# A change to a kernel

A Trainium2 kernel in raw Bass. Each change is traced through the code before it is run; then its result is given, and at the end why.

## The inputs

From the reference program:

~~~python
kernel_name = 'mk_prb_d4_jaxref_r8_53f7dc'
~~~

The reference program's inputs, by name, type and shape:

~~~text
L0_attn_x: float32 [2, 1024, 256]
L0_attn_W_in: float32 [1024, 256]
L0_attn_conv_w: float32 [512, 1, 4]
L0_attn_conv_b: float32 [512]
L0_attn_W_out: float32 [256, 512]
L0_attn_W_mlp1: float32 [1024, 256]
L0_attn_W_mlp2: float32 [256, 1024]
L0_ffn_base_w: float32 [256, 256]
L0_ffn_base_b: float32 [256]
L0_ffn_router_w: float32 [8, 256]
L0_ffn_router_b: float32 [8]
L0_ffn_lora_A: float32 [8, 256, 16]
L0_ffn_lora_B: float32 [8, 16, 256]
L1_attn_w_dq: float32 [192, 256]
L1_attn_w_uq: float32 [256, 192]
L1_attn_w_dkv: float32 [64, 256]
L1_attn_w_ukv: float32 [512, 64]
L1_attn_w_out: float32 [256, 256]
L1_ffn_lut: float32 [16]
L1_ffn_gate_idx: int32 [688, 256]
L1_ffn_up_idx: int32 [688, 256]
L1_ffn_down_idx: int32 [256, 688]
L2_attn_w_qkv: float32 [768, 256]
L2_attn_w_proj: float32 [256, 256]
L2_attn_b_proj: float32 [256]
L2_ffn_router_w: float32 [8, 256]
L2_ffn_w1: float32 [1024, 256]
L2_ffn_b1: float32 [1024]
L2_ffn_w2: float32 [256, 1024]
L2_ffn_b2: float32 [256]
L3_attn_q_w: float32 [256, 256]
L3_attn_k_w: float32 [256, 256]
L3_attn_v_w: float32 [256, 256]
L3_attn_g_w: float32 [256, 256]
L3_attn_out_w: float32 [256, 256]
L3_attn_fc1_w: float32 [256, 1024]
L3_attn_fc1_b: float32 [1024]
L3_attn_fc2_w: float32 [1024, 256]
L3_attn_fc2_b: float32 [256]
L3_attn_retn_norm_w: float32 [256]
L3_attn_final_norm_w: float32 [256]
L3_ffn_w_gate_up: float32 [2048, 256]
L3_ffn_w_proj: float32 [256, 1024]
~~~

## The kernel

This version passes the check below. Parts that the changes do not touch are left out, as marked.

~~~python
from contextlib import ExitStack
import concourse.bass as bass
from concourse import mybir
F32 = mybir.dt.float32
F32R = mybir.dt.float32r
BF16 = mybir.dt.bfloat16
U32 = mybir.dt.uint32
ALU = mybir.AluOpType
ACT = mybir.ActivationFunctionType
AX = mybir.AxisListType
P = 128
BATCH, SEQ, DIM = 2, 1024, 256
TOKENS = BATCH * SEQ
TILES = TOKENS // P
CHUNK = 512
CHUNKS = TOKENS // CHUNK
TPC = CHUNK // P
# ... lines 18 to 20 left out
class Signal:
    def __init__(self, sem, per, by=1):
        self.sem, self.per, self.by = sem, per, by
    def at(self, turn, k=None):
        value = self.by * (self.per * turn + (self.per if k is None else k))
        return max(value, 0) if isinstance(value, int) else value
def f32(ap):
    return ap[:].bitcast(F32)
class Split:
    def __init__(self, hi, lo):
        self.hi, self.lo = hi, lo
# ... lines 32 to 34 left out
    pe.matmul(out, stationary.hi, moving.hi, start=start, stop=False, skip_group_check=shared)
    pe.matmul(out, stationary.hi, moving.lo, start=False, stop=False, skip_group_check=shared)
    return pe.matmul(out, stationary.lo, moving.hi, start=False, stop=stop, skip_group_check=shared)
def build_layer0(nc, g, ins):
    DI, MLP, R, TAPS = 512, 1024, 16, 4
    NI, NM = DI // P, MLP // P
    HALO = TAPS - 1
    ER = EXPERTS * R
    sems, x, ident, bank = g.sems, g.x, g.ident, g.bank
    LAYER = "l0_"
    def sig(name, per, by=1):
        return Signal(sems(LAYER + name), per, by)
    sb = g.pool.alloc
# ... lines 48 to 65 left out
    xp = sb("xp", [P, NI, HALO + CHUNK], F32)
    conv = sb("conv", [P, NI, CHUNK], F32)
    zs = sb("zs", [P, NI, CHUNK], F32)
    yT = g.pool.split("yT", [P, NI, CHUNK])
# ... lines 70 to 84 left out
    g.stage = g.pool.borrowed("stage", [P, SLOTS, STAGE], F32)
    hid = g.pool.split("hidden", [P, NM, CHUNK])
    weights = g.Weights(LAYER, [
        ("in", w_in, ins["L0_attn_W_in"]), ("ra", w_ra, ins["L0_router_loraA"]),
# ... lines 89 to 94 stand in the diff
    normed = sig("normed", TPC)
# ... lines 96 to 99 left out
    fm_full = sig("fm_full", 2 * NI + NM)
    fm_act = sig("fm_act", 2 * NI + NM)
    fm_dve = sig("fm_dve", NM)
    halo_done = sig("halo", 1)
    conv_done = sig("conv_done", TAPS * NI)
    sx_done = sig("sx_done", NI)
    y_done = sig("y_done", NI)
    y_hi = sig("y_hi", NI)
    y_lo = sig("y_lo", NI)
# ... lines 109 to 124 left out
    TM = [bank[6], bank[7]]
# ... lines 126 to 136 stand in the diff
                pe.wait_ge(tr_free.sem, tr_free.at(c, k - 1))
# ... lines 138 to 148 left out
            def wait_fm_free(eng, n):
                c, k = divmod(n, fm_full.per)
                if k < 2 * NI:
                    eng.wait_ge(fm_act.sem, fm_act.at(c, k + 1))
                else:
                    eng.wait_ge(fm_dve.sem, fm_dve.at(c, k - 2 * NI + 1))
            for c in range(CHUNKS):
# ... lines 156 to 158 left out
                weights.ready(pe, "in")
                for j in range(2 * NI):
# ... lines 161 to 215 left out
        def scalar(act):
            def high(c, k, dst):
                act.wait_ge(tr_full.sem, tr_full.at(c, k + 1))
                act.activation(dst, TR[(7 * c + k) % 2][:], ACT.Copy).then_inc(tr_hi.sem, 1)
            def middle(c, p):
                act.wait_ge(mid_full.sem, mid_full.at(c, p + 1))
                both = MID[:, 0:272].rearrange("p (q n) -> p q n", q=2)
                act.activation(mid[:, 2 * p:2 * p + 2, :], both[:, :, 0:ER], ACT.Copy)
                act.activation(lg[:, 2 * p:2 * p + 2, :], both[:, :, ER:ER + EXPERTS], ACT.Copy).then_inc(mid_act.sem, 1)
            def convolved(c, j):
                act.wait_ge(conv_done.sem, conv_done.at(c, TAPS * (j + 1)))
                act.activation(conv[:, j, :], conv[:, j, :], ACT.Silu).then_inc(sx_done.sem, 1)
# ... lines 228 to 233 stand in the diff
                for f in range(KD):
                    high(c, H_T + f, hT.hi[:, f, :])
                if c:
                    act.wait_ge(conv_done.sem, conv_done.at(c - 1))
# ... lines 238 to 243 stand in the diff
                        act.activation(xp[:, j, HALO:], FM[n % 3][:], ACT.Copy).then_inc(fm_act.sem, 1)
                        if j < KD:
                            high(c, XN_T + j, xnT.hi[:, j, :])
                    else:
                        act.activation(zs[:, j - NI, :], FM[n % 3][:], ACT.Silu).then_inc(fm_act.sem, 1)
                        if j > NI:
                            if j == 2 * NI - 1:
                                middle(c, 0)
                            convolved(c, j - NI - 1)
                        if j > NI + 1:
                            y_high(c, j - NI - 2)
                convolved(c, NI - 1)
                y_high(c, NI - 2)
                y_high(c, NI - 1)
                middle(c, 1)
                high(c, MID_T, midT.hi[:, :])
                for f in range(KD):
                    high(c, H2_T + f, h2T.hi[:, f, :])
                for j in range(NM):
                    k = 2 * NI + j
                    act.wait_ge(fm_full.sem, fm_full.at(c, k + 1))
                    act.activation(hid.hi[:, j, :], FM[(fm_full.per * c + k) % 3][:], ACT.Relu).then_inc(fm_act.sem, 1)
        def vector(dve):
            dve.wait_ge(g.x_in.sem, g.x_in.at(0))
            def low(c, k, dst):
                dve.wait_ge(tr_hi.sem, tr_hi.at(c, k + 1))
# ... lines 270 to 275 stand in the diff
                for t in range(TPC):
                    dve.wait_ge(moments.sem, moments.at(c, t + 1))
                    dve.bn_aggr(mv[:, t, :], stats[:, t, :]).then_inc(moments.sem, 1)
            def normalise(c):
# ... lines 280 to 282 left out
                for t in range(TPC):
                    dve.tensor_scalar(xn[:, t, :], x[:, c * TPC + t, :], mv[:, t, 0:1], sc[:, 1, t:t + 1],
                                      ALU.subtract, ALU.mult).then_inc(normed.sem, 1)
# ... lines 286 to 289 left out
            def gated(c, j):
                dve.wait_ge(sx_done.sem, sx_done.at(c, j + 1))
                dve.wait_ge(fm_act.sem, fm_act.at(c, NI + j + 1))
# ... lines 293 to 299 stand in the diff
                    low(c, H_T + f, hT[:, f, :])
# ... lines 301 to 304 left out
                for f in range(KD):
                    low(c, XN_T + f, xnT[:, f, :])
                dve.wait_ge(halo_done.sem, halo_done.at(c))
                for j in range(NI):
# ... lines 309 to 311 left out
                    for tap in range(1, TAPS):
                        dve.wait_ge(conv_done.sem, conv_done.at(c, TAPS * j + tap))
# ... lines 314 to 322 stand in the diff
                                      router_b[:].unsqueeze(1).to_broadcast([P, 2, EXPERTS]),
# ... lines 324 to 335 left out
                raised(dve.tensor_tensor(gs[:, 0, :], top[:, :, 1], top[:, :, 0], ALU.subtract))
# ... lines 337 to 379 left out
                for j in range(NM):
# ... lines 381 to 384 left out
                    dve.scalar_tensor_tensor(out=hid.lo[:, j, :], in0=FM[(fm_full.per * c + k) % 3][:], scalar=0.0,
                                             in1=f32(hid.hi[:, j, :]), op0=ALU.max, op1=ALU.subtract)\
# ... lines 387 to 393 left out
        def gpsimd(pool):
            def scale(c):
# ... lines 396 to 407 left out
# ... lines 408 to 414 stand in the diff
                    if c:
                        pool.wait_ge(tm_full.sem, tm_full.at(c - 1))
                    pool.tensor_tensor(yT.lo[:, j, :], conv[:, j, :], f32(yT.hi[:, j, :]), ALU.subtract)\
# ... lines 418 to 447 left out
class Norm:
# ... lines 449 to 473 left out
    def normalise(self, dve, c):
        dve.wait_ge(self.scales.sem, self.scales.at(c))
        for t in range(TPC):
            dve.tensor_scalar(self.xn[:, t, :], self.g.x[:, c * TPC + t, :], self.mv[:, t, 0:1],
                              self.sc[:, 1, t:t + 1], ALU.subtract, ALU.mult).then_inc(self.normed.sem, 1)
def build_layer1(nc, g, ins):
    HEADS, HD, QC, KVC, INTER, LUT = 16, 16, 192, 64, 688, 16
    QH = QC // 2
    NF = -(-INTER // P)
    REST = INTER - (NF - 1) * P
# ... lines 484 to 489 left out
    sb, split = g.pool.alloc, g.pool.split
    def sig(name, per, by=1):
        return Signal(g.sems("l1_" + name), per, by)
# ... lines 493 to 510 left out
    TABLE, DOWN = KD * INTER, NF * DIM
# ... lines 512 to 514 left out
    def borrower(stack):
        return lambda name, shape, dtype=F32R: stack.enter_context(nc.sbuf_tensor(g.pool.prefix + name, shape, dtype))
    with ExitStack() as s:
        borrow = borrower(s)
        g.stage = borrow("stage", [P, SLOTS, stage_width], F32)
# ... lines 520 to 544 left out
    weights = g.Weights("l1_", [
# ... lines 546 to 617 left out
    class Programs:
# ... lines 619 to 657 left out
        def tensor(pe):
# ... lines 659 to 668 left out
            def look_up(n):
                pe.wait_ge(ghost_lo.sem, ghost_lo.at(n - 1))
                for i in range(LUT):
                    pe.wait_ge(mask_full.sem, mask_full.at(n, i + 1))
                    for b in range(GB):
                        width = min(CHUNK, TABLE - b * CHUNK)
# ... lines 675 to 679 left out
            def project(c):
# ... lines 681 to 717 left out
                for j in range(NF):
                    width = P if j < NF - 1 else REST
# ... lines 720 to 727 left out
                for p in range(2):
                    pe.wait_ge(tm_free.sem, tm_free.at(c, 2))
                    for t in (2 * p, 2 * p + 1):
                        for j in range(NF):
                            width = P if j < NF - 1 else REST
# ... lines 733 to 740 left out
            def maximum_scores(G, u):
# ... lines 742 to 749 left out
                for half in range(-(-keys // CHUNK)):
                    n = min(CHUNK, keys - half * CHUNK)
                    last = keys <= (half + 1) * CHUNK
# ... lines 753 to 838 left out
        def scalar(act):
            def high(c, u, n, dst, src):
                act.wait_ge(fm_full.sem, fm_full.at(c, u + 1))
                act.activation(dst, src, ACT.Copy).then_inc(fm_act.sem, 1)
            def project(c):
                for f in range(KD):
# ... lines 845 to 847 left out
                    act.activation(xnT.hi[:, f, :], TR[f][:], ACT.Copy).then_inc(tr_hi.sem, 1)
# ... lines 849 to 861 left out
                if c == 0:
                    for n, (dst, _) in enumerate(ghosts):
                        act.wait_ge(mask_used.sem, mask_used.at(n))
                        for b in range(GB):
                            cols = slice(b * CHUNK, min((b + 1) * CHUNK, TABLE))
                            act.activation(dst.hi[:].rearrange("p a b -> p (a b)")[:, cols],
                                           GHOST[b][:, 0:cols.stop - cols.start], ACT.Copy).then_inc(ghost_hi.sem, 1)
# ... lines 869 to 871 left out
                def hidden_high(j):
                    width = P if j < NF - 1 else REST
                    act.wait_ge(fm_dve.sem, fm_dve.at(c, NPROJ + j + 1))
                    act.activation(hid.hi[0:width, j, :], hf[0:width, j % 2, :], ACT.Copy).then_inc(h_hi.sem, 1)
                for j in range(NF):
                    width = P if j < NF - 1 else REST
# ... lines 878 to 885 left out
            def attend(b):
                G0 = GROUPS * b
                for G in range(G0, G0 + GROUPS):
                    for s in range(STEPS + 1):
# ... lines 890 to 897 left out
                        if s in (TPC, STEPS):
# ... lines 899 to 902 left out
                            act.activation(ot[:, Q, :], OT[:], ACT.Copy).then_inc(ot_free.sem, 1)
                for t in range(QT):
                    for f in range(KD):
                        n = KD * t + f
                        act.wait_ge(aT_full.sem, aT_full.at(b, n + 1))
# ... lines 908 to 913 stand in the diff
                attend(b)
        def vector(dve):
            dve.tensor_copy(ident16[:], ident[:]).then_inc(prep.sem, 1)
            dve.tensor_copy(masks[:], g.masks[:]).then_inc(prep.sem, 1)
# ... lines 918 to 924 stand in the diff
                    .then_inc(diag_done.sem, 1)
            for i in range(LUT):
                dve.wait_ge(diag_done.sem, diag_done.at(0, i + 1))
                dve.scalar_tensor_tensor(out=diag.lo[:, i, :], in0=ident[:], scalar=lut[:, i:i + 1],
                                         in1=f32(diag.hi)[:, i, :], op0=ALU.mult, op1=ALU.subtract)\
# ... lines 930 to 954 left out
            def project(c):
# ... lines 956 to 973 left out
                for j in range(NF):
                    width = P if j < NF - 1 else REST
# ... lines 976 to 982 left out
                    dve.tensor_tensor(hf[0:width, j % 2, :], FM[(fm_full.per * c + u) % 3][0:width, :],
                                      sg[0:width, j % 2, :], ALU.mult).then_inc(fm_dve.sem, 1)
# ... lines 985 to 989 left out
            def attend(b):
# ... lines 991 to 1016 left out
                for t in range(QT):
                    for f in range(KD):
                        n = KD * t + f
                        dve.wait_ge(aT_hi.sem, aT_hi.at(b, n + 1))
                        dve.tensor_tensor(aT.lo[:, t % 2, f, :], ST[(KD * QT * b + n) % 3][:, 0:P],
                                          f32(aT.hi[:, t % 2, f, :]), ALU.subtract).then_inc(aT_lo.sem, 1)
# ... lines 1023 to 1025 left out
            for b in range(BATCH):
                project(2 * b)
                project(2 * b + 1)
# ... lines 1029 to 1035 stand in the diff
                    a = pool.tensor_copy(table[:], picked[:, 0, :])
# ... lines 1037 to 1041 left out
            pool.tensor_tensor(w_down.lo[:].rearrange("p a b -> p (a b)"), table[:],
                               f32(w_down.hi).rearrange("p a b -> p (a b)"), ALU.subtract).then_inc(down_lo.sem, 1)
            def stack(G):
                grp = G % GROUPS
                pool.wait_ge(st_full.sem, st_full.at(G - 2))
                for i in range(GROUP):
                    tile, at = head_place(GROUP * grp + i)
                    pair, e = divmod(i, 2)
                    for r, src in enumerate((k.hi, k.hi, k.lo)):
# ... lines 1051 to 1053 left out
            for c in range(CHUNKS):
                if c + 1 < CHUNKS:
# ... lines 1056 to 1063 left out
                for j in range(NF):
                    width = P if j < NF - 1 else REST
                    pool.wait_ge(h_hi.sem, h_hi.at(c, j + 1))
                    pool.tensor_tensor(hid.lo[0:width, j, :], hf[0:width, j % 2, :], f32(hid.hi[0:width, j, :]),
                                       ALU.subtract).then_inc(h_lo.sem, 1)
# ... lines 1069 to 1072 left out
def build_layer2(nc, g, ins):
    HEADS, HD, MLP, TOP, CAPACITY = 8, 32, 1024, 2, 64
# ... lines 1075 to 1077 left out
    NM = MLP // P
    QT = SEQ // P
    x, ident, bank = g.x, g.ident, g.bank
    sb, split = g.pool.alloc, g.pool.split
    def sig(name, per, by=1):
        return Signal(g.sems("l2_" + name), per, by)
# ... lines 1084 to 1103 left out
    ix = sb("top_index", [P, TILES, 8], U32)
# ... lines 1105 to 1111 stand in the diff
        hf = borrow("hidden_f", [P, 2, CHUNK], F32)
# ... lines 1113 to 1117 left out
    v_flat = Split(*(part[:].rearrange("p t h w -> p t (h w)") for part in (v.hi, v.lo)))
# ... lines 1119 to 1122 left out
    oT = split("oT", [P, 2, KD, P])
# ... lines 1124 to 1129 stand in the diff
    tr_hi = sig("tr_hi", KD)
# ... lines 1131 to 1165 left out
    class Programs:
# ... lines 1167 to 1173 left out
        def tensor(pe):
# ... lines 1175 to 1267 left out
            for b in range(BATCH):
                project(2 * b)
                project(2 * b + 1)
                if b == 0:
                    weights.ready(pe, "2")
                attend(b)
            count(0)
            pe.wait_ge(res_free.sem, res_free.at(1))
            pe.wait_ge(o_done.sem, o_done.at(1))
            for c in range(CHUNKS):
                mlp(c)
        def scalar(act):
            def project(c):
                chunk = slice(c * CHUNK, (c + 1) * CHUNK)
                part = slice((c % 2) * CHUNK, (c % 2 + 1) * CHUNK)
                for f in range(KD):
                    act.wait_ge(tr_full.sem, tr_full.at(c, f + 1))
                    act.activation(xnT.hi[:, f, chunk], TR[f][:], ACT.Copy).then_inc(tr_hi.sem, 1)
# ... lines 1286 to 1288 left out
                for t in range(TPC):
# ... lines 1290 to 1292 left out
                    act.activation(v.hi[:, T, :, 0:HD], TM[t % 2][:, DIM:].rearrange("p (h d) -> p h d", h=HEADS),
                                   ACT.Copy).then_inc(kv_act.sem, 1)
            def attend(b):
                act.wait_ge(vk_masked.sem, vk_masked.at(b))
                act.activation(vk.hi[:], vkf[:], ACT.Copy).then_inc(vk_hi.sem, 1)
                for t in range(QT):
                    act.wait_ge(oT_full.sem, oT_full.at(b, t + 1))
# ... lines 1300 to 1308 stand in the diff
            act.wait_ge(consts_in.sem, consts_in.at(0))
            for c in range(CHUNKS):
# ... lines 1311 to 1315 left out
        def vector(dve):
            norm.moments_of(dve, 0)
            norm.normalise(dve, 0)
# ... lines 1319 to 1327 stand in the diff
                chunk = slice(c * CHUNK, (c + 1) * CHUNK)
                part = slice((c % 2) * CHUNK, (c % 2 + 1) * CHUNK)
                for f in range(KD):
                    dve.wait_ge(tr_hi.sem, tr_hi.at(c, f + 1))
                    dve.tensor_tensor(xnT.lo[:, f, chunk], TR[f][:], f32(xnT.hi[:, f, chunk]), ALU.subtract)\
                        .then_inc(tr_free.sem, 1)
                if c + 1 < CHUNKS:
                    norm.moments_of(dve, c + 1)
                for f in range(KD):
                    dve.wait_ge(q_act.sem, q_act.at(c, f + 1))
                    dve.scalar_tensor_tensor(out=q.lo[:, f, part], in0=FM[f][:], scalar=0.0, in1=f32(q.hi[:, f, part]),
                                             op0=ALU.max, op1=ALU.subtract).then_inc(q_dve.sem, 1)
                if c + 1 < CHUNKS:
                    dve.wait_ge(tr_full.sem, tr_full.at(c))
                    norm.normalise(dve, c + 1)
                for t in range(TPC):
                    T = (c % 2) * TPC + t
                    dve.wait_ge(kv_act.sem, kv_act.at(c, t + 1))
                    dve.scalar_tensor_tensor(out=k.lo[:, T, :], in0=TM[t % 2][:, 0:DIM], scalar=0.0,
                                             in1=f32(k.hi[:, T, :]), op0=ALU.max, op1=ALU.subtract)
                    dve.tensor_tensor(v.lo[:, T, :, 0:HD], TM[t % 2][:, DIM:].rearrange("p (h d) -> p h d", h=HEADS),
                                      f32(v.hi[:, T, :, 0:HD]), ALU.subtract).then_inc(kv_dve.sem, 1)
# ... lines 1350 to 1352 left out
            def attend(b):
# ... lines 1354 to 1358 left out
                dve.tensor_tensor(vk.lo[:], vkf[:], f32(vk.hi[:]), ALU.subtract).then_inc(vk_lo.sem, 1)
                for t in range(QT + 2):
# ... lines 1361 to 1372 left out
                    if 1 <= t <= QT:
                        r = t - 1
                        dve.wait_ge(oT_hi.sem, oT_hi.at(b, r + 1))
                        dve.tensor_tensor(oT.lo[:, r % 2, :, :], TR[r % 2][:, 0:DIM].rearrange("p (f n) -> p f n", f=KD),
                                          f32(oT.hi[:, r % 2, :, :]), ALU.subtract).then_inc(oT_lo.sem, 1)
# ... lines 1378 to 1388 left out
            def top_two():
                dve.wait_ge(lg_done.sem, lg_done.at(CHUNKS - 1))
# ... lines 1391 to 1396 left out
                dve.tensor_tensor(ed[:, :, 0:EXPERTS], lg[:], top[:, :, 0:1].to_broadcast([P, TILES, EXPERTS]),
                                  ALU.subtract).then_inc(route_ed.sem, 1)
# ... lines 1399 to 1406 left out
            def token_scales():
# ... lines 1408 to 1422 left out
                dve.wait_ge(route.sem, route.at(0, k))
# ... lines 1424 to 1432 stand in the diff
            def hidden_high(c, j):
                dve.wait_ge(fm_free.sem, fm_free.at(c, j + 1))
                dve.tensor_copy(hid.hi[:, j, :], hf[:, j % 2, :]).then_inc(h_hi.sem, 1)
            for c in range(CHUNKS):
# ... lines 1437 to 1440 left out
                for p in range(2):
# ... lines 1442 to 1446 left out
                    for i in range(2):
                        T = c * TPC + 2 * p + i
                        dve.scalar_tensor_tensor(out=x[:, T, :], in0=tmp[:, i, :], scalar=scale[:, T:T + 1],
# ... lines 1450 to 1456 stand in the diff
# ... lines 1457 to 1461 left out
            for c in range(CHUNKS):
                for j in range(NM):
                    pool.wait_ge(h_hi.sem, h_hi.at(c, j + 1))
                    pool.tensor_tensor(hid.lo[:, j, :], hf[:, j % 2, :], f32(hid.hi[:, j, :]), ALU.subtract)\
                        .then_inc(h_lo.sem, 1)
    return Programs
def build_layer3(nc, g, ins):
    HEADS, HD, MLP, HID, GROUP = 16, 16, 1024, 1024, 64
# ... lines 1470 to 1472 left out
    NM, NH = MLP // P, HID // P
    QT = SEQ // P
    x, ident, bank = g.x, g.ident, g.bank
    sb, split = g.pool.alloc, g.pool.split
    def sig(name, per, by=1):
        return Signal(g.sems("l3_" + name), per, by)
# ... lines 1479 to 1510 left out
    g.stage = g.pool.borrowed("stage", [P, SLOTS, STAGE], F32)
    PIECE = 2 * DIM * 2
    with ExitStack() as s:
        def borrow(name, shape, dtype):
            return s.enter_context(nc.sbuf_tensor(g.pool.prefix + name, shape, dtype))
# ... lines 1516 to 1548 left out
    weights = g.Weights("l3_", [
        ("qkvg", w_qkvg, ins["L3_w_qkvg"]), ("o", w_o, ins["L3_w_out"]), ("1", w_1, ins["L3_w_fc1"]),
        ("2", w_2, ins["L3_w_fc2"])])
    GU_TILES, D_TILES = 2 * HID // P, KD
    pieces = [("gu", n) for n in range(GU_TILES * DIM // PIECE)] + [("d", n) for n in range(D_TILES * HID // PIECE)]
# ... lines 1554 to 1607 left out
    H_T, XN_T, TILE_T, H2_T = 0, 2, 4, 4 + 3 * TPC
# ... lines 1609 to 1621 left out
    class Programs:
# ... lines 1623 to 1633 left out
        def tensor(pe):
# ... lines 1635 to 1644 left out
            pe.wait_ge(t_out.sem, t_out.at(len(pieces) - 1))
            weights.ready(pe, "2")
            pe.wait_ge(prep.sem, prep.at(0))
            def transpose_tiles(c, k, src, f, ready):
                pe.wait_ge(ready.sem, ready.at(c))
# ... lines 1650 to 1664 left out
            def gate_up(c, j):
                for up in range(2):
                    fm_wait(c, 2 * j + up)
                    cols = slice(up * HID + j * P, up * HID + (j + 1) * P)
                    for f in range(KD):
                        for part in (xnT.hi, xnT.lo):
                            m = pe.matmul(fm(c, 2 * j + up)[:], w_gu[:, f, cols], part[:, f, :],
                                          start=f == 0 and part is xnT.hi, stop=f == KD - 1 and part is xnT.lo)
                    m.then_inc(fm_full.sem, 1)
            def retention(c, t):
                T = c * TPC + t
                tok = slice(t * P, (t + 1) * P)
                k = TILE_T + 3 * t
# ... lines 1678 to 1686 left out
                m.then_inc(vg_full.sem, 1)
                for j in hid_pair(T, t)[:1]:
                    gate_up(c, j)
                if t:
                    retention_result(c, t - 1)
                pe.wait_ge(rk_done.sem, rk_done.at(T))
                pe.wait_ge(tr_free.sem, tr_free.at(c, k - 1))
                for b in range(4):
                    m = pe.transpose(tr(c, k)[:, b * P:(b + 1) * P], rk[:, b * P:(b + 1) * P], ident[:])
                m.then_inc(tr_full.sem, 1)
                pe.wait_ge(kd_done.sem, kd_done.at(T))
                pe.wait_ge(vg_used.sem, vg_used.at(T))
                for f in range(KD):
                    m = pe.matmul(BB[:, f * HPB * VW:(f + 1) * HPB * VW], kd[:, f * P:(f + 1) * P],
# ... lines 1701 to 1729 left out
                pe.wait_ge(tr_free.sem, tr_free.at(c, k))
                for b in range(4):
                    m = pe.transpose(tr(c, k + 1)[:, b * P:(b + 1) * P], oT[:, b * P:(b + 1) * P], ident[:])
                m.then_inc(tr_full.sem, 1)
            def retention_result(c, t):
                T = c * TPC + t
                k = TILE_T + 3 * t
                pe.wait_ge(y_done.sem, y_done.at(T))
                pe.wait_ge(tr_free.sem, tr_free.at(c, k + 1))
                for f in range(KD):
                    m = pe.transpose(tr(c, k + 2)[:, f * P:(f + 1) * P], y[:, f * P:(f + 1) * P], ident[:])
                m.then_inc(tr_full.sem, 1)
                pe.wait_ge(tr_free.sem, tr_free.at(c, k + 3))
                pe.wait_ge(at_used.sem, at_used.at(T))
                for f in range(KD):
                    m = product(pe, AT[0][:, 0:DIM], yT[:, f, :], w_o[:, f, :], start=f == 0, stop=f == KD - 1)
                m.then_inc(xo_full.sem, 1)
            for c in range(CHUNKS):
# ... lines 1748 to 1761 left out
                for p in range(2):
                    for t in (2 * p, 2 * p + 1):
                        for j in range(NH):
                            for part in (hid.hi, hid.lo):
                                m = pe.matmul((BA, BB)[p][:, (t % 2) * DIM:(t % 2 + 1) * DIM],
                                              part[:, j, t * P:(t + 1) * P], w_d[:, j, :],
                                              start=j == 0 and part is hid.hi, stop=j == NH - 1 and part is hid.lo)
                    m.then_inc(tm_full.sem, 1)
                    if p == 0:
                        retention_result(c, TPC - 1)
                for f in range(KD):
                    transpose_tiles(c, H2_T + f, h, f, h2_done)
                pe.wait_ge(tr_free.sem, tr_free.at(c))
# ... lines 1775 to 1789 left out
        def scalar(act):
            def magnitudes(n):
                act.wait_ge(raw_in[n % 2].sem, raw_in[n % 2].at(n // 2))
                act.wait_ge(t_dve.sem, t_dve.at(n - 2))
                act.activation(w16[:, n % 2, :], raw[:, n % 2, :], ACT.Copy).then_inc(t_w16.sem, 1)
# ... lines 1795 to 1797 left out
            for n, (kind, i) in enumerate(pieces):
                if n == 0:
                    magnitudes(0)
                if n + 1 < len(pieces):
                    magnitudes(n + 1)
                for half in range(2):
                    act.wait_ge(t_full.sem, t_full.at(n, half + 1))
                    bank16 = FM[half].bitcast(BF16)[:, 0:4 * P]
                    if kind == "gu":
                        r = 4 * i + 2 * half
                        act.activation(w_gu[:, :, r * P:(r + 2) * P].rearrange("p f (r n) -> p r f n", r=2),
                                       bank16.rearrange("p (r f n) -> p r f n", r=2, f=KD), ACT.Copy).then_inc(t_out.sem, 1)
                    else:
# ... lines 1811 to 1817 stand in the diff
                act.wait_ge(fm_dve.sem, fm_dve.at(c, j))
                act.activation(sg[:], fm(c, 2 * j)[:], ACT.Silu).then_inc(fm_act.sem, 1)
                act.wait_ge(fm_dve.sem, fm_dve.at(c, j + 1))
                act.activation(hid.hi[:, j, :], hf[:, j % 2, :], ACT.Copy).then_inc(h_hi.sem, 1)
                act.wait_ge(sqs_done.sem, sqs_done.at(c, j))
                act.activation(sq[:], hf[:, j % 2, :], ACT.Square).then_inc(sq_done.sem, 1)
            def high(c, k, dst, width, scale=1.0):
                act.wait_ge(tr_full.sem, tr_full.at(c, k + 1))
                act.activation(dst, width, ACT.Copy, scale=scale).then_inc(tr_act.sem, 1)
            def result_high(c, t):
                k = TILE_T + 3 * t
                act.wait_ge(xo_full.sem, xo_full.at(c * TPC + t - 1))
                high(c, k + 2, yT.hi[:], tr(c, k + 2)[:, 0:DIM].rearrange("p (f n) -> p f n", f=KD))
            for c in range(CHUNKS):
                if c:
                    act.wait_ge(tm_full.sem, tm_full.at(c - 1))
                for f in range(KD):
                    high(c, H_T + f, hT.hi[:, f, :], tr(c, H_T + f)[:], norm1[:, f:f + 1])
                for f in range(KD):
                    high(c, XN_T + f, xnT.hi[:, f, :], tr(c, XN_T + f)[:])
                for t in range(TPC):
                    T = c * TPC + t
                    k = TILE_T + 3 * t
# ... lines 1841 to 1852 left out
                    act.activation(oT, BA[:], ACT.Copy).then_inc(out_used.sem, 1)
# ... lines 1854 to 1865 left out
        def vector(dve):
# ... lines 1867 to 1907 left out
            dve.wait_ge(t_out.sem, t_out.at(len(pieces) - 1))
# ... lines 1909 to 1921 left out
            def low(c, k, dst, src, scale=None):
                dve.wait_ge(tr_act.sem, tr_act.at(c, act_reads(k)))
                if scale is None:
                    i = dve.tensor_tensor(dst.lo, src, f32(dst.hi), ALU.subtract)
                else:
                    i = dve.scalar_tensor_tensor(out=dst.lo, in0=src, scalar=scale, in1=f32(dst.hi), op0=ALU.mult,
                                                 op1=ALU.subtract)
                i.then_inc(tr_free.sem, 1)
# ... lines 1930 to 2003 left out
            def retention_result(c, t):
                T = c * TPC + t
                k = TILE_T + 3 * t
                dve.wait_ge(y_steps.sem, y_steps.at(T))
                dve.tensor_tensor(y[:].rearrange("p (h d) -> p h d", h=HEADS),
                                  y[:].rearrange("p (h d) -> p h d", h=HEADS),
                                  sm[:, 5, :].unsqueeze(2).to_broadcast([P, HEADS, HD]), ALU.mult)\
                    .then_inc(y_done.sem, 1)
                low(c, k + 2, yT[:], tr(c, k + 2)[:, 0:DIM].rearrange("p (f n) -> p f n", f=KD))
                dve.wait_ge(xo_full.sem, xo_full.at(T))
                dve.tensor_tensor(x1[:, t, :], AT[0][:, 0:DIM], xn[:, t, :], ALU.add).then_inc(x1_done.sem, 1)
                dve.wait_ge(x1_done.sem, x1_done.at(T))
                dve.bn_stats(st2[:, t, :], x1[:, t, :]).then_inc(x1_moments.sem, 1)
# ... lines 2017 to 2054 left out
        def gpsimd(pool):
# ... lines 2056 to 2098 left out
            def rms_scale(c):
# ... lines 2100 to 2107 left out
                pool.wait_ge(rms.sem, rms.at(c, 3))
# ... lines 2109 to 2115 stand in the diff
                    retention(c, t)
# ... lines 2117 to 2125 left out
                if c + 1 < CHUNKS:
# ... lines 2127 to 2139 left out
    at, out = 0, []
# ... lines 2141 to 2172 left out
class Pool:
    def __init__(self, nc, prefix, stack):
        self.nc, self.prefix, self.stack = nc, prefix, stack
    def alloc(self, name, shape, dtype):
        return self.stack.enter_context(self.nc.sbuf_tensor(self.prefix + name, shape, dtype))
    def split(self, name, shape):
        return Split(self.alloc(name + "_hi", shape, F32R), self.alloc(name + "_lo", shape, F32R))
    def borrowed(self, name, shape, dtype):
        with self.nc.sbuf_tensor(self.prefix + name, shape, dtype) as t:
            return t
STAGE = 2048
SLOTS = 3
class Weights:
# ... lines 2186 to 2193 stand in the diff
            hi, lo = (("p a b -> p (a b)", d) for d in (dst.hi, dst.lo))
            hi, lo = (d[:].rearrange(r) if len(d.shape) == 3 else d[:] for r, d in (hi, lo))
            for a in range(0, cols, STAGE):
                b = min(a + STAGE, cols)
                self.pieces.append((hi[0:rows, a:b], lo[0:rows, a:b], src[:, a:b], rows, b - a))
            self.last[key] = len(self.pieces)
    def load(self, sp, first=0, last=None):
# ... lines 2201 to 2223 stand in the diff
    runs = []
# ... lines 2225 to 2233 left out
def build_program(nc, ins, out, stop_after=None):
    with ExitStack() as ctx:
        g = Globals()
        g.sems = lambda name: ctx.enter_context(nc.semaphore(name))
# ... lines 2238 to 2242 left out
        g.ident, g.iota8 = consts[:, 0:P], consts[:, P:P + 8]
# ... lines 2244 to 2250 stand in the diff
        cleared = g.sems("cleared")
        programs, layer_sems = [], []
        for n, build in enumerate(LAYERS[:stop_after]):
            with ExitStack() as layer:
# ... lines 2255 to 2258 left out
                g.sems = layer_sem
                g.pool = Pool(nc, f"l{n}_", layer)
# ... lines 2261 to 2264 left out
        x_dram, out_dram = ins["x"].rearrange(tiled, p=P), out.rearrange(tiled, p=P)
        def joined(eng, n):
            eng.drain().then_inc(g.layer_done.sem, 1)
            if eng is nc.gpsimd:
                eng.wait_ge(g.layer_done.sem, g.layer_done.at(n))
                for run in layer_sems[n]:
                    eng.sem_clear(run).then_inc(cleared, 1)
            eng.wait_ge(cleared, sum(len(runs) for runs in layer_sems[:n + 1]))
# ... lines 2273 to 2284 stand in the diff
                    .then_inc(out_done.sem, 16)
            sp.wait_ge(out_done.sem, out_done.at(0))
        @block.tensor
        def _(pe):
            pe.wait_ge(g.consts_in.sem, g.consts_in.at(0))
            for n, p in enumerate(programs):
# ... lines 2291 to 2293 left out
        def _(act):
            for n, p in enumerate(programs):
                p.scalar(act)
                joined(act, n)
        @block.vector
        def _(dve):
            dve.wait_ge(g.consts_in.sem, g.consts_in.at(0))
            for n, p in enumerate(programs):
                p.vector(dve)
                joined(dve, n)
        @block.gpsimd
        def _(pool):
            pool.wait_ge(g.consts_in.sem, g.consts_in.at(0))
            for n, p in enumerate(programs):
# ... lines 2308 to 2343 left out
def kernel(**inputs):
# ... lines 2345 to 2348 left out
    ins = {k: nc.dram_tensor("in_" + k, v.shape, mybir.dt.from_np(v.dtype), kind="ExternalInput").ap()
# ... lines 2350 to 2391 left out
    for name, (at, n) in L3_LAYOUT:
        consts[:, at:at + n] = table[name]
    d["L3_consts"] = consts
~~~

## The check

Each version is built for the chip and then run in the instruction-level simulator with its race detector on. The run must end, and the outputs must be finite and agree with the reference within bounds. A version can fail by a data race, a semaphore race, a deadlock, NaN or inf, wrong values, a read of memory that it has not written, or a refusal by the build. The simulator fills memory that was never written with NaN and refuses most reads of bytes that still belong to an earlier tile.

## Change 1, to the kernel above

~~~diff
--- before.py
+++ after.py
@@ -89,6 +89,7 @@
         ("out", w_out, ins["L0_attn_W_out"]), ("m1", w_m1, ins["L0_attn_W_mlp1"]),
         ("m2", w_m2, ins["L0_attn_W_mlp2"]), ("base", w_base, ins["L0_ffn_base_w"]),
         ("lb", w_lb, ins["L0_ffn_lora_B"])])
+    LATE = len(weights.pieces) - 2
     consts_in = sig("consts_in", 4, 16)
     moments = sig("moments", 2 * TPC)
     scales = sig("scales", 6)
@@ -126,11 +127,12 @@
     H_T, XN_T, MID_T, H2_T = 0, 2, 4, 5
     class Programs:
         def sync(sp):
-            weights.load(sp)
+            weights.load(sp, 0, 2)
             for dst, name in ((conv_w, "L0_conv_w"), (conv_b, "L0_conv_b")):
                 sp.dma_start(dst[:], ins[name]).then_inc(consts_in.sem, 16)
             for dst, name in ((base_b, "L0_ffn_base_b"), (router_b, "L0_ffn_router_b")):
                 sp.dma_start(dst[:], ins[name].partition_broadcast(P)).then_inc(consts_in.sem, 16)
+            weights.load(sp, 2)
         def tensor(pe):
             def transpose_tiles(c, k, src, f, ready):
                 pe.wait_ge(ready.sem, ready.at(c))
@@ -228,6 +230,8 @@
             def y_high(c, j):
                 act.wait_ge(y_done.sem, y_done.at(c, j + 1))
                 act.activation(yT.hi[:, j, :], conv[:, j, :], ACT.Copy).then_inc(y_hi.sem, 1)
+            weights.high(act, 0)
+            weights.high(act, 1)
             for c in range(CHUNKS):
                 if c:
                     act.wait_ge(tm_full.sem, tm_full.at(c - 1))
@@ -238,6 +242,8 @@
                     act.wait_ge(y_done.sem, y_done.at(c - 1))
                 act.wait_ge(halo_done.sem, halo_done.at(c))
                 for j in range(2 * NI):
+                    if c == 0 and 2 <= j < LATE + 2:
+                        weights.high(act, j)
                     act.wait_ge(fm_full.sem, fm_full.at(c, j + 1))
                     n = fm_full.per * c + j
                     if j < NI:
@@ -270,6 +276,7 @@
                 dve.tensor_tensor(dst.lo, TR[(7 * c + k) % 2][:], f32(dst.hi), ALU.subtract).then_inc(tr_free.sem, 1)
             def moments_of(c):
                 if c:
+                    dve.wait_ge(g.x_rest_in.sem, g.x_rest_in.at(0))
                     dve.wait_ge(scales.sem, scales.at(c - 1))
                 for t in range(TPC):
                     dve.bn_stats(stats[:, t, :], x[:, c * TPC + t, :]).then_inc(moments.sem, 1)
@@ -293,7 +300,8 @@
                 dve.tensor_tensor(conv[:, j, :], conv[:, j, :], zs[:, j, :], ALU.mult).then_inc(y_done.sem, 1)
             moments_of(0)
             normalise(0)
-            weights.highs(dve)
+            weights.low(dve, 0)
+            weights.low(dve, 1)
             dve.wait_ge(consts_in.sem, consts_in.at(0))
             for c in range(CHUNKS):
                 for f in range(KD):
@@ -314,9 +322,14 @@
                         dve.scalar_tensor_tensor(out=conv[:, j, :], in0=xp[:, j, tap:tap + CHUNK],
                                                  scalar=conv_w[:, j, tap:tap + 1], in1=conv[:, j, :],
                                                  op0=ALU.mult, op1=ALU.add).then_inc(conv_done.sem, 1)
+                    if c == 0 and j < LATE:
+                        weights.low(dve, 2 + j)
                     if j:
                         gated(c, j - 1)
                 gated(c, NI - 1)
+                if c == 0:
+                    for n in range(2 + NI, 2 + LATE):
+                        weights.low(dve, n)
                 for p in range(2):
                     dve.wait_ge(mid_act.sem, mid_act.at(c, p + 1))
                     dve.tensor_tensor(lg[:, 2 * p:2 * p + 2, :], lg[:, 2 * p:2 * p + 2, :],
@@ -408,7 +421,6 @@
                 step(pool.tensor_scalar(sc[:, 4, :], sc[:, 3, :], 1e-24 / DIM, None, ALU.max))
                 step(pool.tensor_tensor(sc[:, 5, :], sc[:, 4, :], g.minus_half[:, 0:TPC], ALU.pow))
             scale(0)
-            weights.lows(pool)
             for c in range(CHUNKS):
                 for j in range(NI):
                     pool.wait_ge(y_hi.sem, y_hi.at(c, j + 1))
@@ -908,6 +920,8 @@
                         act.wait_ge(res_full.sem, res_full.at(b, t - 1))
                         act.activation(aT.hi[:, t % 2, f, :], ST[(KD * QT * b + n) % 3][:, 0:P], ACT.Copy)\
                             .then_inc(aT_hi.sem, 1)
+            for n in range(len(weights.pieces)):
+                weights.high(act, n)
             for b in range(BATCH):
                 project(2 * b)
                 project(2 * b + 1)
@@ -918,7 +932,8 @@
             dve.memset(v[:, :, :, HD:VW], 1.0).then_inc(prep.sem, 1)
             norm.moments_of(dve, 0)
             norm.normalise(dve, 0)
-            weights.highs(dve)
+            for n in range(len(weights.pieces)):
+                weights.low(dve, n)
             dve.wait_ge(lut_in.sem, lut_in.at(0))
             for i in range(LUT):
                 dve.tensor_scalar(diag.hi[:, i, :], ident[:], lut[:, i:i + 1], None, ALU.mult)\
@@ -1029,7 +1044,6 @@
                 attend(b)
         def gpsimd(pool):
             norm.scale(pool, 0)
-            weights.lows(pool)
             for i in range(LUT):
                 pool.wait_ge(picked_done.sem, picked_done.at(0, i + 1))
                 if i == 0:
@@ -1105,7 +1119,7 @@
     ixf = sb("top_index_f", [P, TILES, 8], F32)
     ed = sb("exps", [P, TILES, EXPERTS + 1], F32)
     small = sb("small", [P, 6, TILES], F32)
-    g.stage = g.pool.borrowed("stage", [P, SLOTS, STAGE], F32)
+    g.stage = sb("stage", [P, SLOTS, STAGE], F32)
     with ExitStack() as s:
         def borrow(name, shape, dtype=F32R):
             return s.enter_context(nc.sbuf_tensor(g.pool.prefix + name, shape, dtype))
@@ -1124,6 +1138,8 @@
     weights = g.Weights("l2_", [
         ("q", w_q, ins["L2_w_q"]), ("kv", w_kv, ins["L2_w_kv"]), ("r", w_r, ins["L2_router"]),
         ("p", w_p, ins["L2_w_proj"]), ("1", w_1, ins["L2_w1"]), ("2", w_2, ins["L2_w2"])])
+    EARLY = weights.last["r"]
+    assert len(weights.pieces) <= EARLY + CHUNKS
     consts_in = sig("consts_in", 5, 16)
     prep = sig("prep", 3)
     tr_full = sig("tr_full", KD)
@@ -1300,9 +1316,16 @@
                     act.wait_ge(res_full.sem, res_full.at(b, t - 1))
                     act.activation(oT.hi[:, t % 2, :, :], TR[t % 2][:, 0:DIM].rearrange("p (f n) -> p f n", f=KD),
                                    ACT.Copy).then_inc(oT_hi.sem, 1)
+            def late_weights(c):
+                if EARLY + c < len(weights.pieces):
+                    weights.high(act, EARLY + c)
+            for n in range(EARLY):
+                weights.high(act, n)
             for b in range(BATCH):
                 project(2 * b)
+                late_weights(2 * b)
                 project(2 * b + 1)
+                late_weights(2 * b + 1)
                 attend(b)
             act.wait_ge(route_ed.sem, route_ed.at(0))
             act.activation(ed[:], ed[:], ACT.Exp).then_inc(exps_done.sem, 1)
@@ -1319,9 +1342,9 @@
             dve.wait_ge(consts_in.sem, consts_in.at(0))
             dve.tensor_copy(tri[:, 0, :], kept[:, 0, :, :].rearrange("p t e -> p (t e)")).then_inc(prep.sem, 1)
             dve.memset(tri[:, 1, :], 1.0).then_inc(prep.sem, 1)
-            weights.highs(dve)
+            for n in range(EARLY):
+                weights.low(dve, n)
             def ones_beside_values():
-                weights.ready(dve, "2")
                 dve.memset(f32(v.lo)[:, :, :, HD:VW], 0.0)
                 dve.memset(f32(v.hi)[:, :, :, HD:VW], 1.0).then_inc(prep.sem, 1)
             def project(c):
@@ -1424,9 +1447,14 @@
                 k = raised(dve.tensor_tensor(scale[:], small[:, 3, :], small[:, 4, :], ALU.add))
                 dve.wait_ge(route.sem, route.at(0, k))
             ones_beside_values()
+            def late_weights(c):
+                if EARLY + c < len(weights.pieces):
+                    weights.low(dve, EARLY + c)
             for b in range(BATCH):
                 project(2 * b)
+                late_weights(2 * b)
                 project(2 * b + 1)
+                late_weights(2 * b + 1)
                 attend(b)
             top_two()
             token_scales()
@@ -1450,7 +1478,6 @@
                                                  in1=x[:, T, :], op0=ALU.mult, op1=ALU.add).then_inc(tm_used.sem, 1)
         def gpsimd(pool):
             norm.scale(pool, 0)
-            weights.lows(pool)
             pool.wait_ge(consts_in.sem, consts_in.at(0))
             for c in range(CHUNKS):
                 if c + 1 < CHUNKS:
@@ -1811,7 +1838,7 @@
                         act.activation(w_d[:, 4 * half:4 * half + 4, i * P:(i + 1) * P],
                                        bank16.rearrange("p (k n) -> p k n", k=4), ACT.Copy).then_inc(t_out.sem, 1)
                 if n and n - 1 < len(weights.pieces):
-                    weights.act_high(act, n - 1)
+                    weights.high(act, n - 1)
             assert len(weights.pieces) < len(pieces)
             def hidden(c, j):
                 act.wait_ge(fm_full.sem, fm_full.at(c, 2 * j + 1))
@@ -2109,7 +2136,8 @@
                 pool.tensor_tensor(hs[:, 3, :], hs[:, 2, :], g.minus_half[:, 0:TPC], ALU.pow).then_inc(rms.sem, 1)
                 pool.wait_ge(rms.sem, rms.at(c, 4))
             rms_scale(0)
-            weights.lows(pool)
+            for n in range(len(weights.pieces)):
+                weights.low(pool, n)
             pool.wait_ge(t_out.sem, t_out.at(len(pieces) - 1))
             for c in range(CHUNKS):
                 for t in range(TPC):
@@ -2186,8 +2214,8 @@
     def __init__(self, g, name, entries):
         self.stage = g.stage
         self.loaded = [g.sems(f"{name}stage_loaded{s}") for s in range(SLOTS)]
-        self.high = g.sems(f"{name}weights_high")
-        self.low = g.sems(f"{name}weights_low")
+        self.high_done = g.sems(f"{name}weights_high")
+        self.low_done = g.sems(f"{name}weights_low")
         self.pieces, self.last = [], {}
         for key, dst, src in entries:
             rows, cols = src.shape
@@ -2201,23 +2229,18 @@
         for n in range(first, len(self.pieces) if last is None else last):
             _, _, src, rows, width = self.pieces[n]
             if n >= SLOTS:
-                sp.wait_ge(self.low, n - SLOTS + 1)
+                sp.wait_ge(self.low_done, n - SLOTS + 1)
             sp.dma_start(self.stage[0:rows, n % SLOTS, 0:width], src).then_inc(self.loaded[n % SLOTS], 16)
-    def act_high(self, act, n):
+    def high(self, act, n):
         hi, _, _, rows, width = self.pieces[n]
         act.wait_ge(self.loaded[n % SLOTS], 16 * (n // SLOTS + 1))
-        act.activation(hi, self.stage[0:rows, n % SLOTS, 0:width], ACT.Copy).then_inc(self.high, 1)
-    def highs(self, eng):
-        for n, (hi, _, _, rows, width) in enumerate(self.pieces):
-            eng.wait_ge(self.loaded[n % SLOTS], 16 * (n // SLOTS + 1))
-            eng.tensor_copy(hi, self.stage[0:rows, n % SLOTS, 0:width]).then_inc(self.high, 1)
-    def lows(self, eng):
-        for n, (hi, lo, _, rows, width) in enumerate(self.pieces):
-            eng.wait_ge(self.high, n + 1)
-            eng.tensor_tensor(lo, self.stage[0:rows, n % SLOTS, 0:width], f32(hi), ALU.subtract)\
-                .then_inc(self.low, 1)
+        act.activation(hi, self.stage[0:rows, n % SLOTS, 0:width], ACT.Copy).then_inc(self.high_done, 1)
+    def low(self, eng, n):
+        hi, lo, _, rows, width = self.pieces[n]
+        eng.wait_ge(self.high_done, n + 1)
+        eng.tensor_tensor(lo, self.stage[0:rows, n % SLOTS, 0:width], f32(hi), ALU.subtract).then_inc(self.low_done, 1)
     def ready(self, eng, key):
-        eng.wait_ge(self.low, self.last[key])
+        eng.wait_ge(self.low_done, self.last[key])
 class Globals:
     pass
 def runs_of(numbers):
@@ -2244,7 +2267,8 @@
         g.masks = consts[:, P + 16:3 * P + 16].rearrange("p (m n) -> p m n", m=2)
         g.minus_half16 = consts[:, 3 * P + 16:3 * P + 32]
         g.minus_half, g.euler = consts[:, P + 8:P + 12], consts[:, P + 12:P + 16]
-        g.x_in = Signal(g.sems("x_in"), CHUNKS, 16)
+        g.x_in = Signal(g.sems("x_in"), 1, 16)
+        g.x_rest_in = Signal(g.sems("x_rest_in"), CHUNKS - 1, 16)
         g.consts_in = Signal(g.sems("consts_in"), 1, 16)
         g.layer_done = Signal(g.sems("layer_done"), 5)
         out_done = Signal(g.sems("out_done"), CHUNKS, 16)
@@ -2273,12 +2297,15 @@
         block = ctx.enter_context(nc.Block())
         @block.sync
         def _(sp):
-            for c in range(CHUNKS):
-                sp.dma_start(g.x[:, c * TPC:(c + 1) * TPC, :], x_dram[:, c * TPC:(c + 1) * TPC, :])\
-                    .then_inc(g.x_in.sem, 16)
+            def load_x(c):
+                return sp.dma_start(g.x[:, c * TPC:(c + 1) * TPC, :], x_dram[:, c * TPC:(c + 1) * TPC, :])
+            load_x(0).then_inc(g.x_in.sem, 16)
             sp.dma_start(consts[:], ins["consts"]).then_inc(g.consts_in.sem, 16)
             for n, p in enumerate(programs):
                 p.sync(sp)
+                if n == 0:
+                    for c in range(1, CHUNKS):
+                        load_x(c).then_inc(g.x_rest_in.sem, 16)
                 joined(sp, n)
             for c in range(CHUNKS):
                 sp.dma_start(out_dram[:, c * TPC:(c + 1) * TPC, :], g.x[:, c * TPC:(c + 1) * TPC, :])\
~~~

### Trace

1. The hunks in order.
 - Layer 0: `LATE = len(weights.pieces) - 2`.
 - Layer 0 sync: pieces 0 and 1, then constants, then pieces from 2.
 - Layer 0 act: `weights.high` for 0 and 1, then one per `j`.
 - Layer 0 `moments_of`: a wait on `x_rest_in`.
 - Layer 0 vector: `weights.low` for 0 and 1, then spread over the `j` loop and after it; pool `lows` removed.
 - Layer 1: highs on act, lows on vector, pool `lows` removed.
 - Layer 2: `stage` becomes a lasting allocation; `EARLY`; `late_weights(c)` on act and vector; `ready(dve, "2")` and pool `lows` removed.
 - Layer 3: `act_high` becomes `high`; the pool loops over `low`.
 - `Weights`: semaphores renamed, methods taken per piece.
 - Globals: `x_in` covers one DMA, and `x_rest_in` covers `CHUNKS - 1`, issued after layer 0's sync.

2. `Weights`. `load` waits `low_done >= n - SLOTS + 1`, so piece 3 needs one low, 4 two, 5 three, 6 four. `high` waits `16 * (n // SLOTS + 1)` on its slot's own semaphore, and only one load per slot is in flight, because the reload waits for that slot's low. `low` waits `high_done >= n + 1`, so the low follows the high. Act reads and writes SBUF, and vector takes two SBUF operands. The method names do not collide with attributes, since those are now `high_done` and `low_done`.

3. Layer 0 counts. The entries are in, ra, out, m1, m2, base, lb. With `STAGE = 2048` and the shapes the names suggest, each is one piece: 7 pieces, `LATE = 5`, `NI = 4`. Act takes highs 2 to 6 at `j` = 2 to 6. Vector takes lows 2 to 5 at `j` = 0 to 3, and low 6 after the last `gated`.

4. Does layer 0's interleave lock? Act at `j=2` to 4 needs loads 2, 3, 4, which need at most two lows, both done before the chunk loop. Act at `j=5` needs load 5, so low 2, which vector issues at `j=0` after the taps and after act's high 2. Vector at `j=1` does low 3 (high at act `j=3`) and then `gated(0, 0)`, which needs `convolved(0, 0)` at act `j=5`. Act `j=6` needs load 6, so low 3, already issued before that `gated`. Vector `j=2` and `j=3` find highs 4 and 5 done. Act at `j=7` runs `middle(0, 0)`, whose tail `ER:ER + EXPERTS` suggests the base weight, so low 5; vector reaches that once `gated(0, 1)` has act's `j=6` work. No cycle shows. Where PE issues its `ready` for base is left out.

5. Layer 0's `stage` is borrowed, and `hid` is allocated after it, so it may cover the same bytes. Can act's Relu overwrite slot 0 (piece 6) before low 6 reads it? Act first runs `high(c, H2_T + f, ...)`, which depends on PE's transposes of h2. Vector's `lg` work, printed after low 6, leads to those. The exact h2 lines are left out, but the vector program order puts low 6 first.

6. The x split. `dve.wait_ge(g.x_in.sem, g.x_in.at(0))` now means 16, matching one DMA. Chunks 1 to 3 raise `x_rest_in` to 48, and `at(0)` is 48. These DMAs follow the issue of piece 6, which needs low 3. If `moments_of(1)` came before the `j` loop, vector would stall ahead of low 2 and block itself. Its call site in the chunk loop is left out; the four unseen lines before the `XN_T` lows have room for the halo's two cases, so no verdict rests here.

7. Layer 1. Act issues every high before `project(0)`, and vector every low after `normalise(dve, 0)`. Piece n's load needs low n-3, and both loops ascend, so they advance together. Pool loses its own place after the lows; its next step is `pool.wait_ge(picked_done.sem, ...)`. Whether the picked memory lies over `stage`, and who raises that semaphore, is left out.

8. Layer 2 pieces. Keys in order are q, kv, r, p, 1, 2. `EARLY = weights.last["r"]` counts the pieces through r. Every key gives at least one piece, since the loop `for a in range(0, cols, STAGE)` always has a first trip. So p, 1 and 2 take indices at or beyond `EARLY`, `EARLY + 1` and `EARLY + 2`. With `MLP = 1024`, a [256, 1024] weight folds to 2 x 1024 = 2048 columns, one piece, so the likely total is 6 with `EARLY = 3`. The assert allows up to `EARLY + 4`, so it passes.

9. When is the last piece split? `late_weights(c)` handles only piece `EARLY + c`. Act and vector both run `project(0)`, `late_weights(0)`, `project(1)`, `late_weights(1)`, `attend(0)`, and only then `project(2)` and `late_weights(2)`. So before `attend(0)`, `low_done` reaches at most `EARLY + 2`, which is 5 for the likely count. The piece of key "2" is number `EARLY + 2` at least, and is lowered after `attend(0)`.

10. Who waits for it sooner? PE in layer 2, printed and outside every hunk:
 `project(2 * b)`, `project(2 * b + 1)`, `if b == 0: weights.ready(pe, "2")`, `attend(b)`.
 `ready` waits `low_done >= self.last["2"]`, at least `EARLY + 3`, likely 6. PE therefore stands before `attend(0)` with the count at 5.

11. Can act and vector finish `attend(0)` without PE? Act waits `oT_full.at(b, t + 1)` and reads `TR[t % 2]`, a PSUM bank that TensorE's transposes fill. Vector waits `oT_hi.at(b, r + 1)`, which act raises after that. With PE held, `oT_full` never reaches its first count, so act never reaches `late_weights(2)` and vector never issues the sixth low. Could another engine raise `low_done`? Pool's `lows` is removed in layer 2, and no other printed line increments it. In the old code all lows ran early on Pool, independent of `attend`; that independence is gone.

12. Remaining places. Layer 2's `stage` is now a lasting allocation that shares no bytes with `v`, so dropping `weights.ready(dve, "2")` before the memsets opens no overlap with stage. It grows the lasting allocation by 3 x 2048 x 4 = 24576 bytes per partition; the other sizes are left out, so no total can be formed. Layer 3 keeps act's highs and pool's lows, with only names changed.

13. Weighing. The layer 2 cycle holds on every schedule: PE waits for low `EARLY + 3`; that low comes after vector's `attend(0)`; that needs PE. An out-of-space build and the unseen layer 0 call site are only possibilities. The forecast is a hang in layer 2, before its first `attend`.

Verdict before the run: it deadlocks (chance of passing: 3 in 100).

### Result

The version deadlocked.

~~~text
DeadlockException: Deadlock detected!
simulate(): machine quiescent with 10 timeline(s) still parked — deadlock:
  Core 0: DVE waits for PE, PE waits for DVE.
  Core 0: DVE is stuck at I-14653 (TensorTensor, kernel.py:1378): l2_vk_full (Sem211) is 0 and must be >= 1. PE I-5919 (Matmult, kernel.py:37) would add 1, but comes 49 instructions after I-5870, where PE is stuck; 1 more instruction would add to it.
  Core 0: PE is stuck at I-5870 (EventSemaphore, just before kernel.py:35): l2_weights_low (Sem196) is 5 and must be >= 6. DVE I-14794 (TensorTensor, kernel.py:2241) would add 1, but comes 84 instructions after I-14653, where DVE is stuck.
  Core 0: ACT is stuck at I-11813 (Activation, kernel.py:1313): l2_vk_masked (Sem212) is 0 and must be >= 1. DVE I-14653 (TensorTensor, kernel.py:1378) would add 1, but DVE is stuck at it; 1 more instruction would add to it.
  Core 0: PL is stuck at I-17064 (EventSemaphore, just before kernel.py:482): l2_moments (Sem189) is 24 and must be >= 32. DVE I-14757 (BNStats, kernel.py:474) would add 1, but comes 60 instructions after I-14653, where DVE is stuck; 7 more instructions would add to it.
  Core 0: SP is stuck at I-263 (DMACopy,
~~~

## Trying a fix

Steps 9 to 11 found it: PE's I-5870 wants l2_weights_low at 6, it is 5, and DVE's I-14794 lies beyond `attend(0)`. The wait must move past `late_weights(2)`; `attend(0)` likely needs only "p", already lowered. Moving the late split instead could disturb its spacing.

~~~diff
--- before.py
+++ after.py
@@ -1285,6 +1285,5 @@
                 project(2 * b)
                 project(2 * b + 1)
-                if b == 0:
-                    weights.ready(pe, "2")
+                weights.ready(pe, "2" if b else "p")
                 attend(b)
             count(0)
~~~

Before `attend(0)` PE now needs four lows, and DVE supplies the fourth in `late_weights(0)`. The wait for six follows PE's `project(3)`, while DVE issues the sixth after `project(2)`, so neither waits on the other. It still precedes `mlp`. The risks are a left-out use of "1" or "2" inside `attend(0)`, and a race in layer 2 or a fault in layer 3 that the hang hid. Chance of passing: 86 in 100.

The patched version passed the check.

The run confirms that the cycle is gone; the patched version was not run on a chip. The patch cures the fault and keeps the late splits. That `attend(0)` needs only "p" was a guess at left-out lines, which the pass supports. "neither waits on the other" is false: PE's wait for six does wait on DVE's sixth low, which precedes vector's `project(3)`.

## Why change 1 failed

Each engine runs its own stream in order, so a wait must not stand before work that the awaited increment itself follows. The Trainium skill's architecture page says engines synchronise only through semaphores, so a chip would hang too (not run). In the passing kernel `weights.highs(dve)` before the projections and `weights.lows(pool)` did all pieces without needing `attend`.

The trace in hindsight. The forecast was right, and steps 9 to 11 decided it. The message confirms the guessed `EARLY` = 3 and six pieces. Step 11 named the `oT_full` and `oT_hi` waits; the engines stopped earlier, vector at `l2_vk_full` and ACT at `l2_vk_masked`, both in `attend(0)`. ACT's wait is printed at the head of its `attend`; vector's is left out.

Step 4's link from `middle` to the base weight is doubtful. The columns `ER:ER + EXPERTS` go to `lg`, to which vector applies `router_b`, and the "ra" entry loads `L0_router_loraA`. So `middle` more likely needs piece 1, which is lowered before the chunk loop; the lines that would settle it are left out, and the step's finding of no cycle stands either way.

Reaching layer 2 settled step 4's interleave, step 6's `moments_of(1)` doubt and step 7's picked doubt as no hang; the build settled the space doubt of step 12. The patched version's pass adds that steps 5, 7 and 12 hid no fault that the check finds, and that layer 3 runs with its renamed methods. Step 3's piece sizes for layer 0 rested on names, and no printed number confirms them.

To carry over. When a producer loop is split so that its last items come after a later phase on the same engine, recount every unchanged wait on its semaphore: a consumer that demands, before that phase, a count reached only after it, and that the phase itself needs, closes a cycle.
